# A change to a kernel

A Trainium2 kernel in raw Bass. Each change is traced through the code before it is run; then its result is given, and at the end why.

## The inputs

From the reference program:

~~~python
kernel_name = 'mk_xattn_ffn_d2_seqx_r4_72fc23'
~~~

The reference program's inputs, by name, type and shape:

~~~text
x: float32 [4, 512, 256]
ctx_1024: float32 [4, 512, 256]
L0_xattn_Wq: float32 [256, 256]
L0_xattn_bq: float32 [256]
L0_xattn_Wk: float32 [256, 256]
L0_xattn_bk: float32 [256]
L0_xattn_Wv: float32 [256, 256]
L0_xattn_bv: float32 [256]
L0_xattn_Wo: float32 [256, 256]
L0_xattn_bo: float32 [256]
L0_ffn_W_up: float32 [1024, 256]
L0_ffn_W_down: float32 [256, 1024]
L0_ffn_W_q: float32 [512, 256]
L0_ffn_keys: float32 [4, 64, 2, 64]
L0_ffn_down_embed: float32 [1024, 256]
L0_ffn_up_embed: float32 [1024, 256]
L1_xattn_Wq: float32 [256, 256]
L1_xattn_Wk: float32 [256, 256]
L1_xattn_Wv: float32 [256, 256]
L1_ffn_ln_gamma: float32 [256]
L1_ffn_ln_beta: float32 [256]
L1_ffn_gate_w: float32 [8, 256]
L1_ffn_w1: float32 [8, 512, 256]
L1_ffn_w2: float32 [8, 256, 512]
~~~

## The kernel

This version passes the check below. Parts that the changes do not touch are left out, as marked.

~~~python
from collections import namedtuple
from contextlib import ExitStack
import numpy as np
import concourse.bass as bass
from concourse import mybir
ALU = mybir.AluOpType
ACT = mybir.ActivationFunctionType
AX = mybir.AxisListType.X
F32 = mybir.dt.float32
F32R = mybir.dt.float32r
F16 = mybir.dt.float16
U32 = mybir.dt.uint32
P = 128
B, T, D = 4, 512, 256
TT, KC = T // P, D // P
H, DH = 16, 16
HG = 4
NG = H // HG
NU = NG * TT
NPAIR = H // 2
SCALE = DH ** -0.5
BIAS, UNITS = 0.1, 10
HALF = 64
BROW = 3 * DH
NB = 2 * TT
MROW = BROW + NB
LEAD = 7
LASTU = B * NU
# ... lines 29 to 46 left out
NTOK = B * T
# ... lines 48 to 52 left out
TAB = {"expert": (0, ME), "upto": (ME, (ME - 1) * ME), "tile": (ME + (ME - 1) * ME, NTILE)}
# ... lines 54 to 57 left out
def shape_constants():
    k = np.arange(T)
    rows = np.zeros((NB + 1, 2, T), np.float32)
    for c in range(TT):
        here = (k // P == c)
        rows[2 * c, 0] = np.where(here, -1, 0)
        rows[2 * c + 1, 0] = np.where(here, k - P * c, 0)
        rows[2 * c, 1] = np.where(here, 0, np.abs(k - P * c))
        rows[2 * c + 1, 1] = np.sign(k // P - c)
    rows[NB, 0] = 1
    i = np.arange(P)
    sel = np.zeros((2 * NK, 2, NX, YK), np.float32)
# ... lines 70 to 74 left out
    e = np.arange(ME)
    tab = np.zeros((P, NTAB), np.float32)
    def put(name, value):
        at, n = TAB[name]
        tab[:, at:at + n] = value
    put("expert", e)
    put("upto", (e[None, :] <= e[:-1, None]).reshape(-1))
    put("tile", np.arange(NTILE))
    put("row", i[:, None])
    put("base", CAP * e)
    put("token", P * np.arange(B * TT)[None, :] + i[:, None])
    return {
        "c_tab": tab, "c_before": (i[:, None] < i[None, :]).astype(np.float16),
        "c_ident": np.eye(P, dtype=np.float32),
        "c_dist": np.abs(i[:, None] - i[None, :]).astype(np.float32),
        "c_rows": rows,
        "c_sel": sel.reshape(2 * NK, -1),
# ... lines 92 to 109 stand in the diff
        steps = {}
        def add(U, kind, b, i):
            nonlocal n
            by = "a" if kind in EMPTIED_BY_ACT else "d"
            count[by] += 1
            job = Job(n, kind, b, i, by, count[by])
            at[L, kind, b, i] = job
            steps.setdefault(U, []).append(job)
            n += 1
        steps["first"] = []
        for kind, i in FIRST if L == 0 else ():
            add("first", kind, 0, i)
        for U in STEPS[L]:
            steps.setdefault(U, [])
# ... lines 124 to 132 stand in the diff
            scores = [("s", V // NU, 4 * (V % NU) + i) for i in range(4)] if V < LASTU else []
            for kind, b, i in scores[:2] + extra + scores[2:]:
                add(U, kind, b, i)
            if U >= 6 and U % 4 == 2 and U - 6 < LASTU:
                add(U, "ot", (U - 6) // NU, (U - 6) % NU // 4)
            if U % 4 == 1 and 0 <= U + 3 < LASTU:
                add(U, "m", (U + 3) // NU, (U + 3) % NU // 4)
        table.append(steps)
    return table, at, n, count
def front_order():
    order = [("xt", 0, 0), ("xt", 1, 0), ("sim", 0, 0), ("sim", 1, 0), ("T", 0, 0)]
    for s in range(NTL + 3):
        if 0 <= s - 3 < NTL:
            order += [("at", s - 3, 0), ("at", s - 3, 1)]
        if s + 2 < NTL:
            order.append(("sim", s + 2, 0))
        if s % 2 and (s + 3) // 2 < NTL // 2:
            order.append(("xt", (s + 3) // 2, 0))
        if s in (13, 14):
            order.append(("k", 0, s - 13))
        if s == 15:
            order += [("v", 0, 0), ("v", 0, 1), ("cx", 0, 0), ("cx", 0, 1), ("q", 0, 0), ("q", 0, 1)]
        if s + 1 < NTL:
            order.append(("T", s + 1, 0))
    return order
def ring_order():
    order = []
    for s in range(NTL + 1):
        if s < NTL:
            order += [("S", s, h) for h in range(RH)]
        if s:
            order.append(("ff", s - 1, 0))
    return order
class Own:
    def __init__(self, eng, sem):
        self.eng, self.sem, self.k = eng, sem, 0
    def __call__(self, ins):
        ins.then_inc(self.sem, 1)
        self.k += 1
    def wait(self):
        self.eng.wait_ge(self.sem, self.k)
def build(nc, a, out):
    ctx = ExitStack()
# ... lines 176 to 182 stand in the diff
        w_first = sb("w_first", [P, 4, KC, D])
        wo = w_first[:, 3]
        wq, wk, wv = [[w_first[:, i], sb(f"w{name}1", [P, KC, D])] for i, name in enumerate("qkv")]
        gw = sb("gw", [P, KC, ME + 1])
        gcol = sb("gcol", [P, 2 * KC])
        gbc = sb("gbc", [P, 2, ME])
        gwb = sb("gwb", [P, KC, ME])
        bqk = sb("bqk", [P, 2, KC])
        bvc = sb("bvc", [P, KC])
        bo_bc = sb("bo_bc", [P, D])
        last_up = sb("last_up", [P, D])
        ident = sb("ident", [P, P])
        ones = sb("ones", [P, P])
        near = sb("near", [P, P])
        before16 = sb("before16", [P, P], F16)
        ones16 = sb("ones16", [P, P], F16)
        tab = sb("tab", [P, NTAB])
        zero = sb("zero", [P, XW])
        x_tok = sb("x_tok", [P, B, TT, D])
        on = sb("on", [P, TT, D])
        oT = sb("oT", [P, T])
# ... lines 204 to 223 left out
        eb = lambda name, shape, dt=F32: early.enter_context(nc.sbuf_tensor(name, shape, dt))
        sq = eb("sq", [P, NPAIR, T], F32R)
        sk = eb("sk", [P, NPAIR, T], F32R)
        pt = eb("pt", [P, 8, T])
        v_aug = eb("v_aug", [P, 2, TT, H, 32])
        hl = eb("hl", [P, 4, 2, T], F32R)
        ctxT = eb("ctxT", [P, 2, KC, T])
        xnT = eb("xnT", [P, KC, T])
# ... lines 232 to 235 left out
        rowc = eb("rowc", [NB + 1, 2, T], F32R)
# ... lines 237 to 242 left out
        xs = eb("xs", [P, 2, KC, T], F32R)
# ... lines 244 to 251 left out
        rowz = sb("rowz", [NB + 1, T])
        pay = sb("pay", [P, 2, TT, XW])
        xnT3 = sb("xnT3", [P, KC, T])
# ... lines 255 to 299 left out
        turned = [hl[:, i] for i in range(2)]
        xst = [buf.rearrange("p (i k t) -> p i k t", i=2, k=KC) for buf in
               [hl[:, 2 + i].rearrange("p i t -> p (i t)") for i in range(2)] + [xs[:, i].rearrange("p k t -> p (k t)") for i in range(2)]]
# ... lines 303 to 309 left out
        ffh = [on[:].rearrange("p t d -> p (t d)"), wff1[:, 1]]
        half_of = lambda buf, i: buf[:, 4 * i:4 * i + 4, :].rearrange("p a t -> p (a t)")
        ff1s = [half_of(sq, i).rearrange("p (k n) -> p k n", k=KC) for i in range(2)]
        downs = [half_of(sk, i).rearrange("p (k n) -> p k n", k=KC) for i in range(2)]
# ... lines 314 to 322 left out
        ps = ctx.enter_context(nc.psum_tensor("ps", [P, 8, 512], F32))
        table, at, jobs, emptied = attention_jobs()
        early_n = range(at[1, "s", 0, 0].n, at[1, "s", 0, 4 * LEAD].n)
        jbank = lambda job: (EARLY if job.n in early_n else JBANK)[job.n % 3]
        inorder = {job.n: job for job in at.values()}
        front = {item: n for n, item in enumerate(front_order())}
        order6 = front_order()
        pairs = {item: n for n, item in enumerate(ring_order())}
        order4 = ring_order()
        pair_of = lambda item: ps[:, 2 + 2 * (pairs[item] % 2):4 + 2 * (pairs[item] % 2), :].rearrange("p a t -> p (a t)")
        s_x = [sem(f"x_in{b}") for b in range(B)]
        s_ctx = [sem(f"ctx_in{i}") for i in range(2)]
        s_wk = sem("key_weights_in"); s_wqk = sem("query_weights_in"); s_w = sem("weights_in"); s_late = sem("late_weights_in"); s_ci = sem("consts_in")
        s_selin = sem("selector_in"); s_sel = sem("selector_ready")
        s_conv = sem("consts_ready"); s_ms = sem("memsets_done"); s_wret_ps = sem("wret_psum")
        s_wret = sem("wret_ready"); s_gi = sem("gate_psum"); s_rowin = sem("const_rows_in"); s_rowc = sem("const_rows_ready")
# ... lines 339 to 345 stand in the diff
        s_n1 = sem("ln1_out"); s_wh = sem("weights_hi"); s_wl = sem("weights_split")
        s_front = sem("front_psum"); s_fe = sem("front_emptied"); s_xsl = sem("x_split")
        s_top = sem("top8_ready"); s_small = sem("top8_exp"); s_rz = sem("top8_sum"); s_cl = sem("clamped_pairs"); s_wc = sem("clamped_weight")
        s_tl = sem("sim_lo")
        s_S = sem("logit_psum"); s_pe = sem("p_exp"); s_pm = sem("p_masked")
        s_hd = sem("hd_psum"); s_u = sem("u_ready"); s_w4 = sem("expert_weights"); s_sum = sem("heads_added"); s_pown = sem("pool_own")
        s_f = sem("ff_psum"); s_fs = sem("ff_silu"); s_pre = sem("first_rows_low"); s_fd = sem("ff_down"); s_yu = sem("y_up"); s_x2 = sem("x2_ready")
        s_cn = sem("first_norm_out"); s_v2 = sem("ln2_seed"); s_r2 = sem("ln2_rstd")
        s_zero = sem("expert_rows_zeroed"); s_tab = sem("tables_in"); s_zr = sem("zero_rows_ready")
        s_raw = [sem(f"raw_weights_in{i}") for i in range(2)]
        s_wsp = sem("expert_weights_split"); s_wxo = [sem(f"expert_weights_out{i}") for i in range(2)]; s_wx = [sem(f"expert_in{e}") for e in range(ME)]
        s_seed = sem("ln3_seed"); s_rs3 = sem("ln3_rstd"); s_ln3 = sem("ln3_out")
        s_gm = sem("gate_shifted"); s_ge = sem("gate_exp"); s_pick = sem("experts_picked")
        s_row = sem("sim_rows_ready"); s_rows = sem("expert_rows_known"); s_sent = [sem(f"rows_sent{i}") for i in range(2)]
        s_tile = sem("tile_tables"); s_xr = [sem(f"tile_in{i}") for i in range(3)]
        s_t1 = sem("tile_turned"); s_xh = sem("tile_hi"); s_xl = sem("tile_split")
        s_up = sem("up_psum"); s_gelu = sem("gelu_ready"); s_t2 = sem("gelu_turned")
        s_gh = sem("gelu_hi"); s_gl = sem("gelu_split"); s_dn = sem("down_psum")
        s_meta = sem("tile_rows_out"); s_y = sem("y_scaled"); s_yo = [sem(f"y_sent{i}") for i in range(3)]
        s_yin = [sem(f"y_in{i}") for i in range(4)]; s_fin = sem("out_ready")
        s_o = sem("out_stored")
        s_own = sem("dve_own")
        NQK, NW, NLATE, NCI, NROW = 2, 8, 9, 3, 4
        kcut = lambda w: w.rearrange("(k p) n -> p k n", p=P)
        tokens = lambda v: v.rearrange("(t p) d -> p t d", p=P)
        block = ctx.enter_context(nc.Block())
        @block.sync
        def _(sp):
            def load_ctx(L, b):
                if L == 0 and b >= 2:
                    sp.wait_ge(s_job, at[0, "v", b - 2, 1].n + 1)
                if L == 1 and b < 2:
                    sp.wait_ge(s_job, at[0, "v", b + 2, 1].n + 1)
                if L == 1 and b == 2:
                    sp.wait_ge(s_front, front["v", 0, 1] + 1)
# ... lines 381 to 407 stand in the diff
                for s in range(2):
                    sp.dma_start(sq[HALF * s + MROW:HALF * s + MROW + 1, 2 * g:2 * g + 2, :].bitcast(F32),
                                 m_sb[8 * s:8 * s + 8, n % 2, :].bitcast(F32)).then_inc(s_mr[n % 2], 16)
            def const_rows(L, s, dst):
                if dst is sk:
                    sp.dma_start(sk[HALF * s + BROW:HALF * s + MROW + 1, :, :].bitcast(F32),
                                 rowc[:, 0, :].bitcast(F32).unsqueeze(1).broadcast_to([NB + 1, NPAIR, T])).then_inc(s_rowin, 16)
                else:
# ... lines 416 to 447 stand in the diff
                    for b in range(B):
# ... lines 449 to 459 stand in the diff
            load_ctx(0, 0)
            for dst, src in ((ident[:], a["c_ident"]), (st_rows, a["c_rows"]), (st_dist, a["c_dist"])):
                sp.dma_start(dst, src).then_inc(s_ci, 16)
            for dst, src in (
                (bo_bc[:], a["bo"].rearrange("(a n) -> a n", a=1).broadcast_to([P, D])), (bvc[:], a["bv"]),
                (st_wq, a["w_ret"].rearrange("(a n) d -> n a d", n=RD)), (st_keys, a["keys"].rearrange("n h p k -> n (h p k)")),
                (gw[:, :, 0:ME], kcut(a["gate"])), (gcol[:, 0:KC], a["gamma"]),
                (gcol[:, KC:2 * KC], a["beta"]), (wo[:], kcut(a["wo0"])),
            ):
                sp.dma_start(dst, src).then_inc(s_w, 16)
            for dst, src in ((tab[:], a["c_tab"]), (before16[:], a["c_before"])):
                sp.dma_start(dst, src).then_inc(s_tab, 16)
            sp.wait_ge(s_rowc, 1)
            for s in range(2):
# ... lines 474 to 480 stand in the diff
            attention(0)
            load_ctx(1, 0)
            load_ctx(1, 1)
            xg_rows = xg.rearrange("(p k) w -> p k w", p=P)
            for i in range(4):
                n = XROWS // P
                k0, k1 = n * i // 4, n * (i + 1) // 4
                sp.dma_start(xg_rows[:, k0:k1, :], zero[:].unsqueeze(1).broadcast_to([P, k1 - k0, XW])).then_inc(s_zero, 16)
            first_rows()
            attention(1)
            sp.wait_ge(s_st, 4 * LASTU)
            sp.wait_ge(s_pv, 2 * LASTU)
            for e in range(4, ME):
                sp.dma_start(wexp[:, (ME - 1 - e) * EW:(ME - e) * EW].bitcast(F32), wx[e]).then_inc(s_wx[e], 16)
            sp.wait_ge(s_tile, 1)
            for i in range(2):
# ... lines 497 to 506 left out
            for b in range(B):
                for i in range(2):
                    sp.dma_start(yfin[:, b, i], tokens(yg[NTOK * i + T * b:NTOK * i + T * (b + 1), :])).then_inc(s_yin[b], 16)
# ... lines 510 to 514 left out
        def _(pool):
            fills = [(eps[:], EPS), (ones[:], 1.0), (v_aug[:], 0.0), (v_aug[:, :, :, :, DH:DH + 1], 1.0),
                     (ones16[:], 1.0), (zero[:], 0.0), (gw[:, :, ME:ME + 1], 1.0 / D)]
            for i, (dst, value) in enumerate(fills):
# ... lines 519 to 521 left out
            def norm(L, b, blocks=range(TT)):
# ... lines 523 to 525 left out
                else:
                    pool.wait_ge(s_job, at[L, "xt", b - 1, 1].n + 1)
# ... lines 528 to 578 left out
            for U in range(LASTU):
# ... lines 580 to 590 left out
                e, part = divmod(U - 5, 6)
                if 0 <= e < ME:
                    if part == 0:
                        split_high(e)
                    if part in (1, 2):
                        split_low(e, part - 1)
# ... lines 597 to 602 left out
            for i, (hi, lo, whole) in enumerate(((downs[0], downs[1], wdown_e), (ff1s[0], ff1s[1], wff1))):
# ... lines 604 to 631 left out
            def add_heads(n):
                for i, h in enumerate((2, 0, 1)):
# ... lines 634 to 679 left out
            for U in STEPS[1]:
                if U >= 6 and U % 4 == 2 and U - 6 < LASTU:
                    b, g = divmod((U - 6) // 4, NG)
                    cols = slice(64 * g, 64 * g + 64)
                    pool.wait_ge(s_jd, at[1, "ot", b, g].done)
                    pool.tensor_tensor(x_tok[:, b, :, cols], x_tok[:, b, :, cols], on[:, :, cols], ALU.add).then_inc(s_res, 1)
                if U == 2:
                    rstd2_newton(2, 4)
                if U in (7, 23):
                    norm(1, 2 + (U - 7) // NU)
                b, part = divmod(U - 21, NU)
                if 0 <= b < B - 1 and part == 0:
                    ln3_newton(b)
                    norm3(b)
                b, part = divmod(U - 33, NU)
                if 0 <= b < B - 1 and part < TT:
                    send_rows(b, (part,))
                if b == B - 1:
                    send_rows(b, range(TT))
                if U in range(11, 27, 2):
                    if U == 11:
                        pool.wait_ge(s_rowin, 16 * NROW * 2)
                    load_expert((U - 11) // 8, (U - 11) // 2 % 4)
# ... lines 703 to 709 stand in the diff
                    pool.wait_ge(s_tile, 1)
                pool.wait_ge(s_meta, j + 1)
                pool.wait_ge(s_y, j + 1)
                pool.indirect_dma_start(yg, bass.IndirectOffsetOnAxis(ap=dest[:, j:j + 1], axis=0), yo[:, j % 3, :], None,
                                        bounds_check=2 * NTOK - 1, oob_is_err=False).then_inc(s_yo[j % 3], 16)
        @block.scalar
        def _(act):
            for dst, src in ((wk[0][:], kcut(a["wk0"])), (bqk[:, 1, :], a["bk"])):
                act.dma_start(dst, src).then_inc(s_wk, 16)
            for dst, src in ((wq[0][:], kcut(a["wq0"])), (bqk[:, 0, :], a["bq"]), (wv[0][:], kcut(a["wv0"]))):
                act.dma_start(dst, src).then_inc(s_wqk, 16)
            def empty(L, job):
                act.wait_ge(s_job, job.n + 1)
                src = ps[:, jbank(job), :]
                if job.kind == "xt":
                    act.copy(xnT[:, job.i, :], src).then_inc(s_ja, 1)
                if job.kind == "on":
                    act.copy(xnT[:, job.i, :], src).then_inc(s_ja, 1)
                if job.kind == "gt":
                    act.copy(xnT3[:, job.i, :], src).then_inc(s_ja, 1)
                if job.kind == "v":
                    if L == 0 and job.b == 0 and job.i == 0:
                        act.wait_ge(s_ms, 4)
                    for h in range(2):
                        ins = act.activation(v_aug[:, job.b % 2, 2 * job.i + h, :, 0:DH],
                                             src[:, h * D:(h + 1) * D].rearrange("p (h c) -> p h c", c=DH), ACT.Relu if L else ACT.Copy)
                    ins.then_inc(s_ja, 1)
# ... lines 737 to 743 stand in the diff
                            act.wait_ge(s_conv, 2)
                        act.activation(dst, src, ACT.Identity, bias=bqk[:, which, job.i:job.i + 1]).then_inc(s_hi, 1)
                    else:
                        act.activation(dst, src, ACT.Relu).then_inc(s_hi, 1)
            def attention(L):
# ... lines 749 to 756 stand in the diff
                    sqrt(1, sd[:, 1:B, :], mv[:, 1:B, :, 1])
                for U in STEPS[L]:
                    Ug = LASTU * L + U
                    if L and U in (-5, -3):
                        weights_copy(NTL - 2 + (U + 5) // 2)
                    if U >= 5 and U % 4 == 1 and U - 5 < LASTU:
                        n = (Ug - 5) // 4
                        act.wait_ge(s_pv, 4 * n + 4)
                        if U > 5:
                            act.wait_ge(s_job, at[L, "ot", (U - 9) // NU, (U - 9) % NU // 4].n + 1)
                        act.copy(oT[:], ps[:, OBANK, :]).then_inc(s_oT, 1)
                    if U == 0:
                        act.wait_ge(s_bo_bc, 1)
                    if L == 1 and U >= 30 and U % NU == 14 and U < 30 + LASTU:
                        act.wait_ge(s_gm, (U - 30) // NU + 1)
                        act.activation(ee[:], lg2[:], ACT.Exp).then_inc(s_ge, 1)
                    for half in range(2):
                        if 0 <= U < LASTU:
                            if half == 0 and U >= 2:
                                act.wait_ge(s_pv, Ug - 1)
                            act.wait_ge(s_st, 2 * Ug + half + 1)
                            act.activation(pt[:, 4 * (U % 2) + 2 * half:4 * (U % 2) + 2 * half + 2, :],
                                           ps[:, 2 + 2 * half:4 + 2 * half, :], ACT.Exp, scale=(BIAS, SCALE)[L]).then_inc(s_e, 1)
                        if half == 0:
# ... lines 781 to 797 stand in the diff
            act.wait_ge(s_ms, 1)
            sqrt(0, sd[:, 0, :], mv[:, 0, :, 1])
            act.wait_ge(s_wk, 16 * 2)
            attention(0)
            def front_copy(dst, item, func=ACT.Copy):
                act.wait_ge(s_front, front[item] + 1)
                act.activation(dst, ps[:, FRONT, :], func).then_inc(s_fe, 1)
            def x_high(p):
                if p >= 4:
                    act.wait_ge(s_f, 2 * (p - 4) + 2)
                    act.wait_ge(s_hd, 2 * (p - 4) + 2)
                front_copy(xst[p % 4][:, 0].rearrange("p k t -> p (k t)"), ("xt", p, 0))
            def sim_copy(n):
                if n >= 2:
                    act.wait_ge(s_front, front["T", n - 2, 0] + 1)
                    act.wait_ge(s_top, n - 1)
                front_copy(simcat[n % 2], ("sim", n, 0))
            def turned_high(n):
                if n >= 2:
                    act.wait_ge(s_S, RH * (n - 1))
                front_copy(turned[n % 2][:, 0], ("T", n, 0))
            def expand(n, h):
# ... lines 820 to 822 left out
                if n >= KEEP[h]:
                    act.wait_ge(*((s_sum, 3 * (n - KEEP[h]) + {2: 1, 0: 2, 1: 3}[h]) if h < 3
                                  else (s_front, front["at", n - KEEP[h], 1] + 1)))
# ... lines 826 to 853 left out
            def weights_copy(n):
                for i in range(2):
                    if n:
                        act.wait_ge(s_yu, n)
                    front_copy(accT[:, 512 * i:512 * i + 512], ("at", n, i))
            def row_high(kind, i):
                front_copy(hl[:, 2 * (kind == "k") + i, 0], (kind, 0, i), ACT.Relu)
            def first_values(i):
                act.wait_ge(s_front, front["v", 0, i] + 1)
                for h in range(2):
                    ins = act.activation(v_aug[:, 0, 2 * i + h, :, 0:DH], ps[:, FRONT, h * D:(h + 1) * D].rearrange("p (h c) -> p h c", c=DH), ACT.Relu)
# ... lines 865 to 939 left out
        def _(pe):
            def bank_free(job):
                if job.n >= 3:
                    last = inorder[job.n - 3]
                    pe.wait_ge({"a": s_ja, "d": s_jd}[last.by], last.done)
            def extra(L, job, part):
                b, i = job.b, job.i
                dst = ps[:, jbank(job), :]
                if part == 0:
                    bank_free(job)
                if job.kind in ("xt", "on", "gt") and part == 0:
                    src = {"xt": xn, "on": on, "gt": pay[:, b % 2]}[job.kind]
                    if job.kind == "on":
                        pe.wait_ge(s_jd, at[L, "ot", b, NG - 1].done)
                    for t in range(TT):
                        if job.kind == "xt" and i == 0:
# ... lines 956 to 960 left out
                if job.kind == "gl" and part == 0:
                    pe.wait_ge(s_ja, at[1, "gt", b, 1].done)
# ... lines 963 to 967 left out
                if job.kind == "rk" and part == 0:
# ... lines 969 to 974 left out
                if job.kind in "kq":
                    w, src = (wk, ctxT[:, b % 2]) if job.kind == "k" else (wq, xnT)
                    if part == 0 and i == 0 and job.kind == "k":
                        pe.wait_ge(s_ctx[b % 2], 16 * (2 * L + b // 2 + 1))
                    if part == 0 and job.kind == "q":
                        pe.wait_ge(s_ja, at[L, "xt", b, 1].done)
                    ins = pe.matmul(dst, w[L][:, part, i * P:(i + 1) * P], src[:, part, :], start=(part == 0), stop=(part == 1))
                    if part:
                        ins.then_inc(s_job, 1)
                if job.kind in ("v", "wo"):
                    w, src = (wv[L], ctxT[:, b % 2]) if job.kind == "v" else (wo, xnT)
                    if job.kind == "wo" and part == 0:
                        pe.wait_ge(s_ja, at[L, "on", b, 1].done)
                    t = 2 * i + part
                    for k in range(KC):
                        ins = pe.matmul(dst[:, part * D:(part + 1) * D], src[:, k, t * P:(t + 1) * P], w[:, k, :], start=(k == 0), stop=(k == KC - 1))
                    if part:
                        ins.then_inc(s_job, 1)
            def score(L, job):
# ... lines 994 to 1000 stand in the diff
            def scores_by_key(L, U, half):
                b, u = divmod(U, NU)
                g, c = divmod(u, TT)
                n = NG * (B * L + b) + g
                if c == 0 and half == 0:
                    pe.wait_ge(s_mr[n % 2], 32 * (n // 2 + 1))
                if U:
                    pe.wait_ge(s_e, 2 * (LASTU * L + U - 1) + half + 1)
                pair = 2 * g + half
                for s in range(2):
                    r = slice(HALF * s, HALF * s + MROW + 1)
                    ins = pe.matmul(ps[:, 2 + 2 * half + s, :], sk[r, pair, c * P:(c + 1) * P], sq[r, pair, :], start=True, stop=True)
                ins.then_inc(s_st, 1)
            def values(L, U):
                b, u = divmod(U, NU)
                g, c = divmod(u, TT)
                Ug = LASTU * L + U
# ... lines 1018 to 1021 left out
                if u == 0 and (b or L == 0):
                    pe.wait_ge(s_ja, at[L, "v", b, 1].done)
# ... lines 1024 to 1031 left out
            def turn_out(L, job):
                bank_free(job)
                pe.wait_ge(s_oT, NG * (B * L + job.b) + job.i + 1)
# ... lines 1035 to 1040 left out
            def turn_max(L, job):
                bank_free(job)
                pe.wait_ge(s_jd, at[L, "s", job.b, 16 * job.i + 15].done)
                n = NG * (B * L + job.b) + job.i
                pe.transpose(ps[0:HG * TT, jbank(job), 0:P], negmax[:, n % 2, :], ident[:]).then_inc(s_job, 1)
            def prologue():
# ... lines 1047 to 1056 left out
                for i, src in enumerate((gw[:, :, 0:ME], gwb[:])):
                    for k in range(KC):
                        ins = pe.matmul(ps[:, 4 + i, 0:ME], ones[:], src[:, k, :], start=(k == 0), stop=(k == KC - 1))
                for k in range(KC):
                    ins = pe.matmul(ps[:, OBANK, 0:D], bv_wide[:, k, :], wo[:, k, :], start=(k == 0), stop=(k == KC - 1))
                ins.then_inc(s_wret_ps, 1)
            def attention(L):
# ... lines 1064 to 1070 left out
                for job in table[L]["first"]:
                    if job.kind == "xt":
# ... lines 1073 to 1077 left out
                    for part in range(2):
                        extra(L, job, part)
# ... lines 1080 to 1082 left out
                for U in STEPS[L]:
                    if L and U in (-5, -3):
                        finish_tile(NTL - 2 + (U + 5) // 2)
                    if L and U == 0:
                        pe.wait_ge(s_x2, NTL // 2)
                        last = inorder[max(n for n in early_n if n % 3 == 2)]
                        pe.wait_ge({"a": s_ja, "d": s_jd}[last.by], last.done)
# ... lines 1090 to 1093 left out
                    extras = [job for job in jobs if job.kind in ("xt", "k", "q", "v", "on", "wo", "gt", "gl", "rk")]
                    keys = 0 <= U < LASTU
# ... lines 1096 to 1103 left out
                    for job in extras:
                        extra(L, job, 0)
                        extra(L, job, 1)
# ... lines 1107 to 1110 left out
                    if 1 <= U <= LASTU:
# ... lines 1112 to 1121 left out
            def front_free(item):
                n = front[item]
                if n:
                    pe.wait_ge(s_fe, n)
                    kind, m, _ = order6[n - 1]
                    if kind == "xt":
                        pe.wait_ge(s_xsl, m + 1)
                    if kind == "T":
                        pe.wait_ge(s_tl, m + 1)
                    if kind in "kq":
                        pe.wait_ge(s_pre, {"k": 1, "q": 3}[kind] + order6[n - 1][2])
# ... lines 1133 to 1138 left out
            def turn_norm(p):
                front_free(("xt", p, 0))
# ... lines 1141 to 1145 left out
            def similarity(n):
                front_free(("sim", n, 0))
                pe.wait_ge(s_xsl, n // 2 + 1)
                tok = slice((n % 2) * P, (n % 2 + 1) * P)
# ... lines 1150 to 1152 left out
            def turn_sim(n):
                front_free(("T", n, 0))
# ... lines 1155 to 1158 left out
            def hidden(n):
# ... lines 1160 to 1163 left out
                tok = slice((n % 2) * P, (n % 2 + 1) * P)
# ... lines 1165 to 1177 left out
            def turn_weights(n, i):
                front_free(("at", n, i))
# ... lines 1180 to 1183 left out
            def add_experts(n, cs):
                for c in cs:
                    if c % 4 == 0:
                        pe.wait_ge(s_fe, front["at", n, c // 4] + 1)
# ... lines 1188 to 1213 left out
            pe.wait_ge(s_jd, at[0, "wo", B - 1, 1].done)
# ... lines 1215 to 1340 left out
        def _(dve):
# ... lines 1342 to 1368 left out
            def empty(L, job):
# ... lines 1370 to 1372 left out
                if job.kind == "s":
                    v, r = divmod(i, 4)
                    n = NG * (B * L + b) + v // 4
                    col = 8 * (r % 2) + 4 * (v // 2 % 2) + 2 * (v % 2) + r // 2
                    dve.tensor_reduce(negmax[:, n % 2, col:col + 1], src, AX, ALU.max, negate=True).then_inc(s_jd, 1)
                if job.kind in ("k", "q"):
                    which = int(job.kind == "k")
                    j = 2 * which + i
                    dve.wait_ge(s_hi, 4 * (B * L + b - L) + {"k": 0, "q": 2}[job.kind] + i + 1)
                    dve.scalar_tensor_tensor(out=hl[:, j, 1], in0=src, scalar=0.0 if L else bqk[:, which, i:i + 1], in1=hl[:, j, 0].bitcast(F32),
                                             op0=ALU.max if L else ALU.add, op1=ALU.subtract).then_inc(s_jd, 1)
                if job.kind == "m":
                    n = NG * (B * L + b) + i
                    if n >= 2:
                        dve.wait_ge(s_mr[n % 2], 32 * (n // 2))
                    dve.tensor_copy(m_sb[:, n % 2, :], src[0:HG * TT, 0:P]).then_inc(s_jd, 1)
                if job.kind == "ot":
                    o4 = src.rearrange("p (t j c) -> p t j c", t=TT, j=HG)
                    if b or i:
                        dve.wait_ge(s_jd, at[L, "ot", (NG * b + i - 1) // NG, (i - 1) % NG].done)
                    own(dve.reciprocal(rec[:], o4[:, :, :, DH]))
                    own.wait()
                    if L == 1 and b:
                        dve.wait_ge(s_res, NG * (b - 1) + i + 1)
                    dve.tensor_tensor(on[:, :, 64 * i:64 * (i + 1)].rearrange("p t (j c) -> p t j c", c=DH), o4[:, :, :, 0:DH],
                                      rec[:].unsqueeze(3).broadcast_to([P, TT, HG, DH]), ALU.mult).then_inc(s_jd, 1)
# ... lines 1399 to 1402 left out
                if job.kind == "wo":
# ... lines 1404 to 1406 left out
                    dve.tensor_tensor(dst, src, dst, ALU.add).then_inc(s_jd, 1)
            def attention(L):
# ... lines 1409 to 1413 left out
                for U in STEPS[L]:
# ... lines 1415 to 1421 left out
                    b, part = divmod(U - 26, NU)
                    if L == 0 and 0 <= b < 3 and part in (0, 1):
                        if part == 0:
                            dve.wait_ge(s_jd, at[0, "wo", b, 1].done)
                        stats(TT * b, x_tok[:, b], range(2 * part, 2 * part + 2))
                        if part:
# ... lines 1428 to 1430 left out
                    b, part = divmod(U - 19, NU)
                    if L == 1 and 0 <= b < B:
                        if part in (0, 1):
                            dve.wait_ge(s_res, NG * (b + 1))
                            stats(0, x_tok[:, b], range(2 * part, 2 * part + 2))
                        if part == 1:
                            ln3_variance(b)
                        if part == 2:
                            ln3_root(b)
                        if part == 9:
                            gate_top(b)
                        if part == 10:
                            gate_index(b)
                        if part == 11:
                            gate_pick(b)
                        if part == 12:
                            gate_weights(b)
                        if part == 13:
# ... lines 1449 to 1475 left out
            def gate_logits(job, src):
# ... lines 1477 to 1479 left out
                dve.tensor_tensor(lg[:], src[:, :, 0:ME], lg2[:], ALU.subtract).then_inc(s_jd, 1)
                dve.wait_ge(s_jd, job.done)
# ... lines 1482 to 1509 left out
            def place_tokens(job, src):
# ... lines 1511 to 1514 left out
                dve.tensor_tensor(base[:], src[:, TT], count, ALU.add).then_inc(s_jd, 1)
# ... lines 1516 to 1520 left out
            def tile_tables():
                per_tile = lambda v, n: v.unsqueeze(1).broadcast_to([P, NTILE, n])
                per_e = lambda v, n: v.unsqueeze(2).broadcast_to([P, NTILE, n])
                dve.wait_ge(s_jd, at[1, "rk", B - 1, 0].done)
# ... lines 1525 to 1588 left out
            def norm1(p):
                if p:
                    dve.wait_ge(s_front, front["xt", p - 1, 0] + 1)
# ... lines 1592 to 1594 left out
            def x_low(p):
                dve.wait_ge(s_fe, front["xt", p, 0] + 1)
                dve.tensor_tensor(xst[p % 4][:, 1].rearrange("p k t -> p (k t)"), ps[:, FRONT, :],
                                  xst[p % 4][:, 0].rearrange("p k t -> p (k t)").bitcast(F32), ALU.subtract).then_inc(s_xsl, 1)
            def turned_low(n):
                dve.wait_ge(s_fe, front["T", n, 0] + 1)
                dve.tensor_tensor(turned[n % 2][:, 1], ps[:, FRONT, :], turned[n % 2][:, 0].bitcast(F32), ALU.subtract).then_inc(s_tl, 1)
            def top8(n):
# ... lines 1603 to 1623 left out
                both = sxy[:, r].rearrange("p h s j -> p (h s) j")
                own(dve.tensor_tensor(ex[:, r, 0:2 * RH, :], both, both[:, :, 0:1].broadcast_to([P, 2 * RH, 8]), ALU.subtract))
# ... lines 1626 to 1636 left out
                dve.scalar_tensor_tensor(out=w, in0=pair_of(("S", n, h)), scalar=thr[:, n % RING, h:h + 1], in1=w, op0=ALU.is_ge, op1=ALU.mult).then_inc(s_pm, 1)
# ... lines 1638 to 1677 left out
            dve.wait_ge(s_jd, at[0, "wo", B - 1, 1].done)
# ... lines 1679 to 1685 left out
            def row_low(kind, i):
                dve.wait_ge(s_fe, front[kind, 0, i] + 1)
                j = 2 * (kind == "k") + i
                dve.scalar_tensor_tensor(out=hl[:, j, 1], in0=ps[:, FRONT, :], scalar=0.0, in1=hl[:, j, 0].bitcast(F32),
                                         op0=ALU.max, op1=ALU.subtract).then_inc(s_pre, 1)
            def first_cx(i):
                dve.wait_ge(s_front, front[("cx", 0, 0) if i else ("xt", NTL // 2 - 1, 0)] + 1)
# ... lines 1693 to 1741 left out
                own(dve.scalar_tensor_tensor(out=dest[:, j:j + 1], in0=second[:, j:j + 1], scalar=x[:, D + ME:D + ME + 1], in1=skip[:, j:j + 1],
                                             op0=ALU.add, op1=ALU.add))
                own_wait(dve.tensor_reduce(wsel[:, j:j + 1], mix[:], AX, ALU.add))
                dve.sem_inc(s_meta, 1)
            tile_low(0)
            for j in range(NTILE):
                dve.wait_ge(s_xr[j % 3], 16 * (j // 3 + 1))
                tile_dest(j)
                if j + 1 < NTILE:
                    tile_low(j + 1)
                gelu_low(j)
            for b in range(B):
                dve.wait_ge(s_yin[b], 32)
                own_wait(dve.tensor_tensor(x_tok[:, b], x_tok[:, b], yfin[:, b, 0], ALU.add))
                dve.tensor_tensor(x_tok[:, b], x_tok[:, b], yfin[:, b, 1], ALU.add).then_inc(s_fin, 1)
def layout(i):
    c = np.ascontiguousarray
# ... lines 1759 to 1765 stand in the diff
        "bq": cols(f("L0_xattn_bq")[order]), "bk": cols(f("L0_xattn_bk")[order]), "bv": cols(f("L0_xattn_bv")), "bo": c(f("L0_xattn_bo")),
        "w_ret": c(f("L0_ffn_W_q")), "keys": c(f("L0_ffn_keys").transpose(3, 0, 2, 1)),
        "down_e": c(f("L0_ffn_down_embed")[expert].T), "up_e": c(f("L0_ffn_up_embed")[expert]),
        "ff1": c(f("L0_ffn_W_up").T), "ff2": c(f("L0_ffn_W_down").T),
        "wq1": c(f("L1_xattn_Wq").T[:, order]), "wk1": c(f("L1_xattn_Wk").T[:, order]), "wv1": c(f("L1_xattn_Wv").T),
        "gate": c(f("L1_ffn_gate_w").T), "gamma": cols(f("L1_ffn_ln_gamma")), "beta": cols(f("L1_ffn_ln_beta")),
        "w1": c(f("L1_ffn_w1").transpose(0, 2, 1)), "w2": c(f("L1_ffn_w2").transpose(0, 2, 1)),
    }
def kernel(**inputs):
    import concourse.bacc as bacc
    from concourse.bass_utils import run_bass_kernel_spmd
    nc = bacc.Bacc("TRN2", target_bir_lowering=False, num_devices=1, dynamic_dma_scratch_size=8192)
    arrays = {**layout(inputs), **shape_constants()}
    aps = {k: nc.dram_tensor("in_" + k, v.shape, mybir.dt.from_np(v.dtype), kind="ExternalInput").ap() for k, v in arrays.items()}
    out = nc.dram_tensor("out", (B, T, D), F32, kind="ExternalOutput").ap()
    build(nc, aps, out)
    r = run_bass_kernel_spmd(nc, [{"in_" + k: v for k, v in arrays.items()}], core_ids=[0])
    return r.results[0]["out"]
~~~

## The check

Each version is built for the chip and then run in the instruction-level simulator with its race detector on. The run must end, and the outputs must be finite and agree with the reference within bounds. A version can fail by a data race, a semaphore race, a deadlock, NaN or inf, wrong values, a read of memory that it has not written, or a refusal by the build. The simulator fills memory that was never written with NaN and refuses most reads of bytes that still belong to an earlier tile.

## Change 1, to the kernel above

~~~diff
--- before.py
+++ after.py
@@ -92,18 +92,16 @@
     }
 Job = namedtuple("Job", "n kind b i by done")
 EMPTIED_BY_ACT = ("xt", "v", "on", "gt")
-PREPARE = {-22: ("xt", 0), -21: ("xt", 1), -20: ("k", 0), -17: ("k", 1), -16: ("q", 0), -15: ("q", 1), -13: ("v", 0), -12: ("v", 1)}
-PREPARE_SECOND = {-17: ("xt", 0), -16: ("xt", 1), -15: ("k", 0), -14: ("k", 1), -13: ("q", 0), -12: ("q", 1), -11: ("v", 0), -10: ("v", 1)}
-FINISH = {21: ("on", 0), 22: ("on", 1), 23: ("wo", 0), 24: ("wo", 1)}
+PREPARE = {-17: ("xt", 0), -16: ("xt", 1), -14: ("k", 0), -13: ("k", 1), -12: ("q", 0), -11: ("q", 1), -10: ("v", 0), -9: ("v", 1)}
+STACKS = {-10: 0, -8: 1, -4: 2, 0: 3}
+FINISH = {22: ("on", 0), 23: ("on", 1), 24: ("wo", 0), 25: ("wo", 1)}
 ROUTE = {25: ("gt", 0), 26: ("gt", 1), 27: ("gl", 0), 31: ("rk", 0)}
 FIRST = (("k", 0), ("k", 1), ("xt", 0), ("xt", 1), ("q", 0), ("q", 1), ("v", 0), ("v", 1))
 SPLIT_OUT = (8, 15, 20, 27, 32, 39, 44, 51)
 LOAD_RAW = (10, 16, 22, 28, 34, 40)
 BUSY = {LASTU + 5: 7, LASTU + 13: 2}
-STEPS = (range(-LEAD, LASTU + 9), range(-LEAD, LASTU + 18))
-prepared = lambda b: PREPARE_SECOND if b == 1 else PREPARE
-STACKS = (None, 10, 12, 12)
-NEXT_CTX = (-LEAD, -9)
+STEPS = (range(-LEAD, LASTU + 10), range(-LEAD, LASTU + 18))
+NEXT_CTX = (-LEAD, -8)
 def attention_jobs():
     n, count, table, at = 0, {"a": 0, "d": 0}, [], {}
     for L in range(2):
@@ -124,9 +122,8 @@
             V = U + LEAD
             extra = []
             for b in range(B):
-                prepare = prepared(b)
-                if b and U - NU * b in prepare:
-                    extra.append((prepare[U - NU * b][0], b, prepare[U - NU * b][1]))
+                if b and U - NU * b in PREPARE:
+                    extra.append((PREPARE[U - NU * b][0], b, PREPARE[U - NU * b][1]))
                 late = (FINISH, ROUTE)[L]
                 if U - NU * b in late:
                     extra.append((late[U - NU * b][0], b, late[U - NU * b][1]))
@@ -176,7 +173,6 @@
     with ctx:
         sb = lambda name, shape, dt=F32: ctx.enter_context(nc.sbuf_tensor(name, shape, dt))
         sem = lambda name: ctx.enter_context(nc.semaphore(name))
-        rows = nc.dram_tensor("qk_rows", (2, B, 4, 3, P, T), F32, kind="Internal").ap()
         xg = nc.dram_tensor("expert_rows", (XROWS, XW), F32, kind="Internal").ap()
         yg = nc.dram_tensor("expert_out", (2 * NTOK, D), F32, kind="Internal").ap()
         wx = nc.dram_tensor("expert_weights_split", (ME, P, EW), F32, kind="Internal").ap()
@@ -339,7 +335,7 @@
         s_bo = sem("bo_psum"); s_bo_bc = sem("bo_ready"); s_va0 = sem("v_pads_ready")
         s_lnv = sem("ln_var"); s_lnd = sem("ln_sd"); s_rstd = sem("ln_rstd"); s_ln = sem("ln_out"); s_ln0 = sem("ln_out_first"); s_ln3l = sem("ln3_out_last")
         s_job = sem("job_psum"); s_jd = sem("job_emptied_dve"); s_ja = sem("job_emptied_act")
-        s_hi = sem("qk_high"); s_dw = sem("rows_written"); s_ld = [sem(f"stack_in{g}") for g in range(NG)]
+        s_hi = sem("qk_high"); s_ld = [sem(f"stack_in{g}") for g in range(NG)]
         s_mr = [sem(f"max_rows_in{i}") for i in range(2)]
         s_st = sem("scoresT_psum"); s_e = sem("probs_ready")
         s_pv = sem("pv_psum"); s_near = sem("near_bias_applied"); s_nr = sem("near_bias_ready"); s_oT = sem("o_copied"); s_xb = sem("x_plus_bo"); s_res = sem("residual_added")
@@ -381,27 +377,21 @@
                 if L == 1 and b == 3:
                     sp.wait_ge(s_job, at[1, "v", 1, 1].n + 1)
                 sp.dma_start(ctxT[:, b % 2], kcut(a["ctx"][b])).then_inc(s_ctx[b % 2], 16)
-            def write_rows(L, b, kind, s):
-                j = 2 * (kind == "k") + s
-                if L and b == 0:
-                    sp.wait_ge(s_pre, {"k": 1, "q": 3}[kind] + s)
-                else:
-                    sp.wait_ge(s_jd, at[L, kind, b, s].done)
-                dst = rows[L, b, j].rearrange("l p t -> p l t")
-                alone, both = (0, slice(1, 3)) if kind == "k" else (2, slice(0, 2))
-                sp.dma_start(dst[:, both, :], hl[:, j].bitcast(F32)).then_inc(s_dw, 16)
-                sp.dma_start(dst[:, alone, :], hl[:, j, 0].bitcast(F32)).then_inc(s_dw, 16)
+            def stack(g, s, dst):
+                for i, part in enumerate((0, 1, 0) if dst is sq else (0, 0, 1)):
+                    at_row = HALF * s + DH * i
+                    sp.dma_start(dst[at_row:at_row + DH, 2 * g:2 * g + 2, :].bitcast(F32),
+                                 hl[2 * DH * g:2 * DH * (g + 1), s if dst is sq else 2 + s, part].bitcast(F32)).then_inc(s_ld[g], 16)
             def load_stacks(L, b, g):
-                if b:
-                    sp.wait_ge(s_st, 2 * (LASTU * L + NU * (b - 1) + 4 * g + 3) + 2)
-                if g == 0:
-                    sp.wait_ge(s_dw, 128 * (B * L + b + 1))
+                sp.wait_ge(s_st, 2 * (LASTU * L + NU * (b - 1) + 4 * g + 3) + 2)
                 for s in range(2):
-                    stack(L, b, g, s, sq)
-                    stack(L, b, g, s, sk)
-            def stack(L, b, g, s, dst):
-                src = rows[L, b, s if dst is sq else 2 + s].rearrange("l (i e) t -> (l i) e t", e=NPAIR)
-                sp.dma_start(dst[HALF * s:HALF * s + BROW, 2 * g:2 * g + 2, :].bitcast(F32), src[:, 2 * g:2 * g + 2, :]).then_inc(s_ld[g], 16)
+                    if g == 0:
+                        sp.wait_ge(s_jd, at[L, "k", b, s].done)
+                    stack(g, s, sk)
+                for s in range(2):
+                    if g == 0:
+                        sp.wait_ge(s_jd, at[L, "q", b, s].done)
+                    stack(g, s, sq)
             def load_max(L, b, g):
                 n = NG * (B * L + b) + g
                 sp.wait_ge(s_jd, at[L, "m", b, g].done)
@@ -416,32 +406,26 @@
                     sp.dma_start(sq[HALF * s + BROW:HALF * s + MROW, :, :].bitcast(F32),
                                  (rowz if L else rowc[:, 1])[0:NB, :].bitcast(F32).unsqueeze(1).broadcast_to([NB, NPAIR, T])).then_inc(s_rowin, 16)
             def first_rows():
-                for s in range(2):
-                    write_rows(1, 0, "k", s)
-                sp.wait_ge(s_dw, 128 * B + 64)
                 sp.wait_ge(s_hd, NTL)
                 for s in range(2):
                     const_rows(1, s, sk)
-                for g in range(NG):
-                    for s in range(2):
-                        stack(1, 0, g, s, sk)
                 for s in range(2):
-                    write_rows(1, 0, "q", s)
+                    sp.wait_ge(s_pre, 1 + s)
+                    for g in range(NG):
+                        stack(g, s, sk)
                 sp.wait_ge(s_f, NTL)
                 sp.wait_ge(s_zr, 1)
                 for s in range(2):
                     const_rows(1, s, sq)
-                sp.wait_ge(s_dw, 128 * (B + 1))
-                for g in range(NG):
-                    for s in range(2):
-                        stack(1, 0, g, s, sq)
+                for s in range(2):
+                    sp.wait_ge(s_pre, 3 + s)
+                    for g in range(NG):
+                        stack(g, s, sq)
             def attention(L):
                 if L == 0:
                     for g in range(NG):
-                        if g == 0:
-                            sp.wait_ge(s_dw, 128)
-                        stack(0, 0, g, 0, sq)
-                        stack(0, 0, g, 0, sk)
+                        for s in range(2):
+                            stack(g, s, sk)
                     sp.wait_ge(s_wret_ps, KC + 1)
                     sp.dma_start(st_sel, a["c_sel"]).then_inc(s_selin, 16)
                 for U in STEPS[L]:
@@ -449,11 +433,8 @@
                         u = U - NU * b
                         if u + 2 in (0, 4, 8, 12):
                             load_max(L, b, (u + 2) // 4)
-                        prepare = prepared(b)
-                        if b and u - 1 in prepare and prepare[u - 1][0] in "kq":
-                            write_rows(L, b, *prepare[u - 1])
-                        if b and u + STACKS[b] in (0, 4, 8, 12):
-                            load_stacks(L, b, (u + STACKS[b]) // 4)
+                        if b and u in STACKS:
+                            load_stacks(L, b, STACKS[u])
                         if b + 2 < B and u == NEXT_CTX[b]:
                             load_ctx(L, b + 2)
             sp.dma_start(x_tok[:, 0], tokens(a["x"][0])).then_inc(s_x[0], 16)
@@ -474,7 +455,7 @@
                 const_rows(0, s, sk)
                 const_rows(0, s, sq)
             for s in range(2):
-                write_rows(0, 0, "k", s)
+                sp.wait_ge(s_jd, at[0, "k", 0, s].done)
             for b in range(1, B):
                 sp.dma_start(x_tok[:, b], tokens(a["x"][b])).then_inc(s_x[b], 16)
             load_ctx(0, 1)
@@ -703,7 +684,7 @@
                 if U in range(41, 57, 2):
                     if U == 41:
                         pool.wait_ge(s_job, at[1, "v", B - 1, 1].n + 1)
-                        pool.wait_ge(s_dw, 128 * 2 * B)
+                        pool.wait_ge(s_ld[NG - 1], 192 * 2 * B)
                     load_expert(2 + (U - 41) // 8, (U - 41) // 2 % 4)
             for j in range(NTILE):
                 if j == 0:
@@ -737,7 +718,7 @@
                 if job.kind in "kq":
                     which = int(job.kind == "k")
                     if L or job.b:
-                        act.wait_ge(s_dw, 128 * (B * L + job.b))
+                        act.wait_ge(s_ld[NG - 1], 192 * (B * L + job.b))
                     dst = hl[:, 2 * which + job.i, 0]
                     if L == 0:
                         if job.kind == "q" and job.b == 0:
@@ -749,8 +730,6 @@
                 for job in table[L]["first"]:
                     empty(L, job)
                 if L == 0:
-                    for s in range(2):
-                        first_query_rows(s)
                     for g in range(NG):
                         first_stacks(g)
                     act.activation(near[:], st_dist, ACT.Exp, scale=-BIAS).then_inc(s_nr, 1)
@@ -781,17 +760,13 @@
                             for job in table[L][U]:
                                 if job.kind in ("xt", "k", "q", "v", "on", "gt"):
                                     empty(L, job)
-            def first_query_rows(s):
-                act.wait_ge(s_jd, at[0, "q", 0, s].done)
-                dst = rows[0, 0, s].rearrange("l p t -> p l t")
-                act.dma_start(dst[:, 0:2, :], hl[:, s].bitcast(F32)).then_inc(s_dw, 16)
-                act.dma_start(dst[:, 2, :], hl[:, s, 0].bitcast(F32)).then_inc(s_dw, 16)
             def first_stacks(g):
-                if g == 0:
-                    act.wait_ge(s_dw, 128)
-                for i, dst in ((1, sq), (3, sk)):
-                    src = rows[0, 0, i].rearrange("l (i e) t -> (l i) e t", e=NPAIR)
-                    act.dma_start(dst[HALF:HALF + BROW, 2 * g:2 * g + 2, :].bitcast(F32), src[:, 2 * g:2 * g + 2, :]).then_inc(s_ld[g], 16)
+                for s in range(2):
+                    if g == 0:
+                        act.wait_ge(s_jd, at[0, "q", 0, s].done)
+                    for i, part in enumerate((0, 1, 0)):
+                        at_row = HALF * s + DH * i
+                        act.dma_start(sq[at_row:at_row + DH, 2 * g:2 * g + 2, :].bitcast(F32), hl[2 * DH * g:2 * DH * (g + 1), s, part].bitcast(F32)).then_inc(s_ld[g], 16)
             def sqrt(i, dst, src):
                 act.wait_ge(s_lnv, i + 1)
                 act.activation(dst, src, ACT.Sqrt, bias=eps[:]).then_inc(s_lnd, 1)
@@ -994,7 +969,7 @@
                 v, i = divmod(job.i, 4)
                 pair, t, s = v // 2, 2 * (v % 2) + i // 2, i % 2
                 if v % 4 == 0 and i == 0:
-                    pe.wait_ge(s_ld[v // 4], 64 * (B * L + job.b + 1))
+                    pe.wait_ge(s_ld[v // 4], 192 * (B * L + job.b + 1))
                 bank_free(job)
                 r = slice(HALF * s, HALF * s + MROW)
                 pe.matmul(ps[:, jbank(job), :], sq[r, pair, t * P:(t + 1) * P], sk[r, pair, :], start=True, stop=True).then_inc(s_job, 1)
@@ -1759,7 +1734,7 @@
     f = lambda n: np.asarray(i[n])
     cols = lambda v: c(v.reshape(KC, P).T)
     expert = np.arange(NE).reshape(NX, 2, YK).transpose(1, 0, 2).reshape(-1)
-    order = np.array([(2 * e + s) * DH + ch for s in range(2) for ch in range(DH) for e in range(NPAIR)])
+    order = np.array([(2 * e + s) * DH + ch for s in range(2) for g in range(NG) for ch in range(DH) for e in (2 * g, 2 * g + 1)])
     return {
         "x": c(f("x")), "ctx": c(f("ctx_1024").transpose(0, 2, 1)),
         "wq0": c(f("L0_xattn_Wq").T[:, order]), "wk0": c(f("L0_xattn_Wk").T[:, order]), "wv0": c(f("L0_xattn_Wv").T), "wo0": c(f("L0_xattn_Wo").T),
~~~

### Trace

1. The diff, hunk by hunk.
- Tables: one `PREPARE` at -17..-9, `STACKS` as step to group, `FINISH` one step later, `STEPS[0]` one longer, `NEXT_CTX[1]` -8.
- `attention_jobs`: one table for all b.
- The DRAM tensor `rows` and the semaphore `s_dw` go.
- SP: `write_rows` goes. `stack` copies `hl` straight into `sq`/`sk`, three DMAs per s. `load_stacks`, `first_rows`, `attention` and the wait before the x loads follow.
- Pool: at U==41, `s_ld[NG - 1]` replaces `s_dw`.
- ACT: the guard on `hl` becomes `s_ld[NG - 1]`. `first_stacks` copies `hl` to `sq`.
- PE: `s_ld` threshold 64 becomes 192.
- `layout`: new column `order`.

2. Does the copy put each channel in its row? The new order gives index 128s + 32g + 2ch + (e-2g). `hl[2 * DH * g:2 * DH * (g + 1), slot, part]` is 32 partitions by 512. The destination is 16 partitions by 2 by 512. Source row 2ch+(e-2g) meets destination (ch, e). Example g=1, s=0, ch=3, e=3: column 39, source row 7 of partitions 32..63, destination row 3, pair 3. This agrees. wq, wk, bq and bk all use `order`. Both sides hold 16384 elements. The partition is dim 0 on each side, as the Trainium skill's DMA page requires, and later dims stay in the row.

3. Are hi and lo paired as before? Old q: `both` = slice(0, 2) takes hi, lo and plane 2 takes hi. New q is (0, 1, 0). Old k: plane 0 hi, planes 1..2 hi, lo. New k is (0, 0, 1). Planes land at HALF*s + 0, 16, 32, ending at 48 = BROW. The constant rows are untouched.

4. Counts on `s_ld[g]`. Per batch: 2 s times 2 tensors times 3 DMAs times 16 = 192. For L0 b=0, SP issues the sk half (96) and ACT the sq half (96). L1 b=0 in `first_rows` gives 96 + 96. The last batch reaches 192*8 = 1536, which is Pool's threshold. Could increments of the next batch meet an earlier wait? `load_stacks` waits on `s_st` of the previous batch's group, and PE passed its own `s_ld[g]` wait before that. Intermediate mixing is excluded.

5. First trip, L0 b=0. SP waits `at[0, "k", 0, s].done` for both s before the `sk` copies. ACT waits q's `.done` per s at g==0, then reads `hl[:, s]`. The DVE write of lo waits for `s_hi`, so one `s_jd` wait covers both parts. ACT makes this wait after emptying every first job, so DVE is not starved by it.

6. Later stacks: is the destination free? Group g of batch b waits `s_st` at u=4g+3 of b-1. For b=1: g=0 at U=6 waits 8; g=1 at U=8 waits 16; g=2 at U=12 waits 24; g=3 at U=16 waits 32. The score jobs reading the same pairs are earlier on PE. The consumers are score groups at U=9, 13, 17 and 21, each later than its stack step. The max rows for b=0 are sent by SP at U=-2, 2, 6 and 10, and `load_max` stands before `load_stacks` in the iteration, so no stack wait blocks the row it depends on. For b=3 the same offsets hold from U=38 to 48.

7. `hl` reuse by ACT. `s_ld[NG - 1] >= 192*(B*L+b)` names only group 3. Do groups 0..2 still read? ACT also waits `s_job` for k. PE waits `s_ld[2]` of b-1 at relative step -15 (U=1 for b=1), while k is at -14 (U=2). The k job therefore carries completion of groups 0..2 to ACT, and group 3 is waited directly. Its load is issued at relative -16 for b≥2, and for b=1 before the loop. For L1 b=1 the loads come from `first_rows`, with the same PE steps. DVE inherits this through `s_hi`.

8. `xnT` and `on`. Relative to b: xt -17, -16; q -12, -11; on(b-2) -10, -9; wo(b-2) -8, -7; next xt at -1. Each overwrite waits on a later `s_job`, so readers have finished. on(b,0) is now at step 22, where ot(b+1,0) writes columns 0:64. `add` places on before ot, and PE turns the jobs in that order, so ot's result follows the transposes. on(b,1) at 23 reads 128:256, next written by ot group 2 at step 30.

9. Steps with two extras. At relative -10: s, s, on, v, s, s, ot. The three-bank rotation makes s3 wait for on and ot wait for v, both emptied by ACT in that same step between the two halves. PE's `for job in extras` handles any number. The last wo is at 48+25=73, and `STEPS[0]` ends at 73. DVE `stats` at U=26 waits for wo from step 25. The DVE emptying lines are left out.

10. Context. Batch 3 is loaded at U=8 behind v(1,1), which now runs at U=7. k(3) runs at U=34. v(b) at -10 writes `v_aug[b % 2]`, last read for b-2 at -16.

11. `first_rows`: sk constants after `s_hd`, then `s_pre` 1 and 2 for k, then sq after `s_f`, `s_pre` 3 and 4. These match `front_free`'s numbering.

12. Pool at U==41. Does the later wait deadlock? 1536 needs group 3 of b=3, which needs `s_st` at U=47. Pool has done the ot additions of U=6..38, so `s_res`=9. DVE's ot at U=42 needs 6 and at U=46 needs 7; `stats` for b=2 needs 12 only at U=51. norm3(1) ran at Pool U=37, before gt(1) at 41. Nothing printed needs Pool between 41 and 47.

13. Does that wait cover all `hl` reads? v(3,1) is at U=39, before PE's waits for b=3: `s_ld[0]` at 41, `s_ld[1]` at 45, `s_ld[2]` at 49. The chain through `s_st` at U=47 covers groups 0 and 1. Group 2's copies, issued by SP at U=44, are covered only by being earlier on SP's queue than group 3's. The Trainium skill's DMA page says completion is not FIFO per issuing engine, so whether this cover holds matters if `load_expert(3, ...)` writes `hl`. The first such load is at Pool U=49. The lines that place `wexp` and define `load_expert` are left out, so the overlap is not shown. Group 3's copies start only after four further score steps, so the bytes are not threatened in time.

14. Correction to step 9: DVE's `on` wait at step 22 uses ot(b,3) from step 18, so no new cycle arises there either.

15. Weighing. Layout, counts, `hl` reuse on ACT, stack destinations and the shifted jobs all close. The riskiest new access is Pool's expert load behind `s_ld[NG - 1]`, with group 2 ordered only by SP's queue position. A data race there is possible, resting on unprinted lines and not certain. The riskiest printed access, ACT's `hl` write, is closed for groups 0..2 by `pe.wait_ge(s_ld[v // 4], 192 * (B * L + job.b + 1))` before job k, and for group 3 by ACT's own `act.wait_ge(s_ld[NG - 1], 192 * (B * L + job.b))`. A pass is the likelier result, with a data race next.

Verdict before the run: it passes the check (chance of passing: 62 in 100).

### Result

The version passed the check. It also gave the right result on a Trainium2 chip.

## Why change 1 passed

A near version failed with a data race:

~~~text
RaceCondition: Single-core race (core 0)
WRITE(xnT) without proper synchronization with prior op READ(xnT) which is PE instruction #397, but this WRITE is only synchronized with PE instructions through #396.
Prior Instruction I-5232 :  PE Matmult wait:S[job_emptied_act]>=10 out=[dt.float32@ps_set+3584:[[4096, 128], [1, 512]]] in=[dt.float32@xnT_set:[[1024, 128], [1, 512]], dt.float32@w_first_set+128:[[2048, 128], [1, 128]]] start_tensor_calc=True stop_tensor_calc=False tile_size=(128, 128) tile_position=(0, 0) 
[cut]
~~~

From that version to this one:

~~~diff
--- before.py
+++ after.py
@@ -95,5 +95,5 @@
 PREPARE = {-17: ("xt", 0), -16: ("xt", 1), -14: ("k", 0), -13: ("k", 1), -12: ("q", 0), -11: ("q", 1), -10: ("v", 0), -9: ("v", 1)}
 STACKS = {-10: 0, -8: 1, -4: 2, 0: 3}
-FINISH = {21: ("on", 0), 22: ("on", 1), 23: ("wo", 0), 24: ("wo", 1)}
+FINISH = {22: ("on", 0), 23: ("on", 1), 24: ("wo", 0), 25: ("wo", 1)}
 ROUTE = {25: ("gt", 0), 26: ("gt", 1), 27: ("gl", 0), 31: ("rk", 0)}
 FIRST = (("k", 0), ("k", 1), ("xt", 0), ("xt", 1), ("q", 0), ("q", 1), ("v", 0), ("v", 1))
@@ -101,5 +101,5 @@
 LOAD_RAW = (10, 16, 22, 28, 34, 40)
 BUSY = {LASTU + 5: 7, LASTU + 13: 2}
-STEPS = (range(-LEAD, LASTU + 9), range(-LEAD, LASTU + 18))
+STEPS = (range(-LEAD, LASTU + 10), range(-LEAD, LASTU + 18))
 NEXT_CTX = (-LEAD, -8)
 def attention_jobs():
~~~

The tightest place is `xnT`. Job q(b+2, 1) reads both halves of it, and ACT's `empty` for on(b, 0) overwrites the first half after `act.wait_ge(s_job, job.n + 1)`. That wait covers only PE jobs numbered up to the on job.

With q at -11, q(2, 1) runs at U=21. `FINISH` at 21 put on(0, 0) in the same step. The loop `for b in range(B)` appends b=0 first, so on got the lower number and ACT's copy could run while q(2, 1) still read `xnT`. The message fits. The read takes weights at `w_first_set+128`, which is `wq` with i=1, part 0. Its wait is `S[job_emptied_act]>=10`, which is `at[0, "xt", 2, 1].done`. The write is ordered only through #396, and the read is #397. The message does not print the writer; likely it is the on(0, 0) copy.

With `FINISH` at 22, on(0, 0) is numbered after q(2, 1), so the same wait orders the copy. The last wo moves to 48+25=73, and `range(-LEAD, LASTU + 10)` still emits it. In the kernel before the change on stood at 21 too, but `PREPARE` ran q(2, 1) at U=17. The deciding rule comes from the code: a wait on `s_job` covers earlier-numbered jobs only.

The trace in hindsight. The forecast was right. Step 8 decided it: q at -12 and -11, on(b-2) at -10 and -9, so each copy into `xnT` waits for a job after q. Recounted, q(2, 1) is at 21 and on(0, 0) at 22.

Step 14 is false in "DVE's `on` wait": the wait on `at[L, "ot", b, NG - 1].done` is PE's, inside `extra`. 

Step 13 rested on left-out lines: where `wexp` lies and what `load_expert` writes. The detector reported no race there and the chip run was right, but neither shows whether group 2's reads overlap those writes. Step 9 left DVE's emptying lines open; the run ended, so no deadlock arose in it.

To carry over. When a job schedule is shifted by table, list for each shared buffer the reading job and the job whose emptying overwrites it, and where both fall in one step check which gets the lower number, since the wait on the job counter covers nothing after its own job.
